# A change to a kernel

A Trainium2 kernel in raw Bass. Each change is traced through the code before it is run; then its result is given, and at the end why.

## The inputs

From the reference program:

~~~python
kernel_name = 'mk_xattn_seq_d4_seqx_r4_6b6b76'
~~~

The reference program's inputs, by name, type and shape:

~~~text
x: float32 [32, 128, 512]
ctx_2048: float32 [32, 128, 512]
mask_Bx1xSxS2_ff0: float32 [32, 1, 128, 128]
mask_BxS2_bf1: bool [32, 128]
L0_xattn_Wq: float32 [512, 512]
L0_xattn_bq: float32 [512]
L0_xattn_Wk: float32 [512, 128]
L0_xattn_bk: float32 [128]
L0_xattn_Wv: float32 [512, 128]
L0_xattn_bv: float32 [128]
L0_xattn_Wo: float32 [512, 512]
L0_xattn_bo: float32 [512]
L0_xattn_gamma: float32 [512]
L0_xattn_beta: float32 [512]
L1_xattn_Wg: float32 [64, 128]
L1_xattn_bg: float32 [64]
L1_xattn_Wtheta: float32 [64, 128]
L1_xattn_btheta: float32 [64]
L1_xattn_Wphi: float32 [64, 128]
L1_xattn_bphi: float32 [64]
L1_xattn_Wz: float32 [128, 64]
L1_xattn_bz: float32 [128]
L1_xattn_gamma: float32 [128]
L1_xattn_beta: float32 [128]
L2_xattn_ln1_w: float32 [512]
L2_xattn_ln1_b: float32 [512]
L2_xattn_ln2_w: float32 [512]
L2_xattn_ln2_b: float32 [512]
L2_xattn_maa_x: float32 [512]
L2_xattn_maa_w1: float32 [512, 160]
L2_xattn_maa_w2: float32 [5, 32, 512]
L2_xattn_maa_stack: float32 [1, 5, 512]
L2_xattn_time_decay: float32 [512]
L2_xattn_td_w1: float32 [512, 64]
L2_xattn_td_w2: float32 [64, 512]
L2_xattn_u: float32 [32, 16, 1]
L2_xattn_Wr: float32 [512, 512]
L2_xattn_Wk: float32 [512, 512]
L2_xattn_Wv: float32 [512, 512]
L2_xattn_Wg: float32 [512, 512]
L2_xattn_Wo: float32 [512, 512]
L2_xattn_gn_w: float32 [512]
L2_xattn_gn_b: float32 [512]
L2_xattn_ffn_maa_k: float32 [512]
L2_xattn_ffn_maa_r: float32 [512]
L2_xattn_Wfk: float32 [512, 512]
L2_xattn_Wfr: float32 [512, 512]
L2_xattn_Wfv: float32 [512, 512]
L3_xattn_ln1_w: float32 [512]
L3_xattn_ln1_b: float32 [512]
L3_xattn_q_w: float32 [512, 512]
L3_xattn_q_b: float32 [512]
L3_xattn_k_w: float32 [512, 512]
L3_xattn_k_b: float32 [512]
L3_xattn_v_w: float32 [512, 512]
L3_xattn_v_b: float32 [512]
L3_xattn_cproj_w: float32 [512, 512]
L3_xattn_cproj_b: float32 [512]
L3_xattn_ln2_w: float32 [512]
L3_xattn_ln2_b: float32 [512]
L3_xattn_fc_w: float32 [512, 2048]
L3_xattn_fc_b: float32 [2048]
L3_xattn_proj_w: float32 [2048, 512]
L3_xattn_proj_b: float32 [512]
~~~

## The kernel

This version passes the check below. Parts that the changes do not touch are left out, as marked.

~~~python
from contextlib import ExitStack
import numpy as np
import concourse.bass as bass
from concourse import mybir
F32 = mybir.dt.float32
U32 = mybir.dt.uint32
U8 = mybir.dt.uint8
ALU = mybir.AluOpType
ACT = mybir.ActivationFunctionType
AX = mybir.AxisListType
B, T, D = 32, 128, 512
P = 128
KC = D // P
G = 4
NG = B // G
TOK = G * T
# ... lines 17 to 25 left out
    def __init__(self, reg, mult=1, add=0):
        self.reg, self.mult, self.add = reg, mult, add
# ... lines 28 to 31 left out
    def exists(self):
        return self.reg is not None or self.add >= 0
class Signal:
    def __init__(self, sem, per):
        self.sem, self.per, self.seen = sem, per, 0
    def up(self, n=1):
        self.seen += n
        return self.sem, n
    def __call__(self, turn, k):
        turn = turn if isinstance(turn, Turn) else Turn(turn)
        return self.sem, turn.times(self.per, self.per + k)
    def all(self, turn):
        return self(turn, self.per)
    def last(self, turn):
        return self(turn, (self.seen - 1) % self.per + 1)
    def before(self, turn, k=None):
        turn = turn if isinstance(turn, Turn) else Turn(turn)
        return self(turn + -1, self.per if k is None else k)
class Ring:
    def __init__(self, items, filled, emptied, banks=RING):
        assert len(items) % banks == 0, len(items)
        self.at = {name: n for n, (name, _) in enumerate(items)}
        self.who = [who for _, who in items]
        self.filled, self.emptied, self.banks = filled, emptied, banks
        self.nth = [self.who[:n + 1].count(w) for n, w in enumerate(self.who)]
    def bank(self, *name):
        return self.at[name] % self.banks
    def ready(self, turn, name, moved=()):
# ... lines 60 to 65 left out
    def full(self, turn, *name):
        return self.filled(turn, self.at[name] + 1)
    def full_before(self, turn, *name):
        return self.filled.before(turn, self.at[name] + 1)
    def out(self, turn, *name):
        n = self.at[name]
        return self.emptied[self.who[n]](turn, self.nth[n])
# ... lines 73 to 76 left out
    def ready(self, turn, name, moved=()):
        return super().ready(turn + self.lag[name[0]], name, moved)
    def full(self, turn, *name):
        return super().full(turn + self.lag[name[0]], *name)
    def out(self, turn, *name):
        return super().out(turn + self.lag[name[0]], *name)
def vec_column(name):
    at = VECS.index(name)
    wide = VECS.index("L3_xattn_fc_b")
    return KC * at if at <= wide else KC * wide + 4 * D // P
def phase_a(nc, dram, stats, kept):
    G = 2
    N = B // G
    TOK = G * T
    NH, KVH, HD = 32, 8, 16
    RH = NH // 2
    WIDE = 2 * HD
    NR = 2 * G
    CI = 64
    SLOTS = [
# ... lines 97 to 103 left out
    ITEMS = {}
    for s in OFF:
# ... lines 106 to 111 left out
        elif s[0] in "qky" or s[:2] == "wy":
            ITEMS[s] = [((s,), "act")]
        elif s[:2] == "pv" or s[0] in "ov":
            ITEMS[s] = [((s,), "dve")]
        else:
            ITEMS[s] = []
    with ExitStack() as ctx:
# ... lines 119 to 125 stand in the diff
        wk, wv = sb("wk", [P, KC, P]), sb("wv", [P, KC, P])
        wgT, wthT, wphT, wzT = sb("wgT", [P, CI]), sb("wthT", [P, 2 * CI]), sb("wphT", [P, 2 * CI]), sb("wzT", [2 * CI, P])
# ... lines 128 to 131 left out
        half, ones = sb("half", [P, 1]), sb("ones", [P, 3 * HD])
# ... lines 133 to 138 left out
        negmax = pair("negmax", [P, RH])
        rec, attT = sb("rec", [P, 2 * T]), pair("attT", [P, KC, T])
        bn, mv = pair("bn", [P, 6]), pair("mv", [P, 2])
        veps, rstd = pair("veps", [P, 1]), pair("rstd", [P, 1])
# ... lines 143 to 148 left out
        pR = ctx.enter_context(nc.psum_tensor("a_pR", [P, RING, 512], F32))
        items = [item for slot in SLOTS for s, _ in slot for item in ITEMS[s]]
        OFF.update({name + g: OFF["th" + g] for name in ("gx", "ph") for g in "01"})
        emptied = {w: sig("emptied_" + w, [i[1] for i in items].count(w)) for w in ("act", "dve")}
        ring = Ring(items, sig("filled", len(items)), emptied)
        loaded_w, loaded_rest, held = sig("loaded_w", 0), sig("loaded_rest", 0), sig("held", 0)
        x_loaded, c_loaded, mask_loaded, k_loaded = sig("x_loaded", 16), sig("c_loaded", 16), sig("mask_loaded", 16), sig("k_loaded", 16 * 32)
# ... lines 156 to 159 left out
        scored, masked, max_found, shifted = (sig(n, NR) for n in ("scored", "masked", "max_found", "shifted"))
        den_inverted = sig("den_inverted", NR)
        xb_ready, var_ready, rstd_ready, whitened, scaled, x1_ready = ([sig(n + str(g), 1) for g in range(G)] for n in
# ... lines 163 to 166 left out
        signals = [ring.filled, emptied["act"], emptied["dve"], x_loaded, c_loaded, mask_loaded, k_loaded, scored, masked, max_found, shifted,
                   den_inverted, cT_stored]
# ... lines 169 to 176 left out
        def full(j, *name):
            return ring.full(when(j, name), *name)
        def out(j, *name):
            return ring.out(when(j, name), *name)
        def take(eng, j, *name):
            eng.wait_ge(*full(j, *name))
            return pR[:, ring.bank(*name), :]
# ... lines 184 to 198 left out
        def skipped(eng, who):
            def skip(at, s):
                mine = [name for name, w in ITEMS[s] if who in (None, w)]
                if mine:
                    n = ring.at[mine[0]]
                    for name in mine if who is None else ():
                        for free in ring.ready(at, name):
                            eng.wait_ge(*free)
                    eng.wait_ge(*(ring.filled(at, n) if who is None else emptied[who](at, ring.nth[n] - 1)))
                    eng.sem_inc(*(ring.filled if who is None else emptied[who]).up(len(mine)))
            return skip
# ... lines 210 to 213 left out
            def wait(value):
                sp.wait_ge(*value)
                sp.sem_inc(held.sem, 1)
# ... lines 217 to 318 left out
            def fill(j, *name, moved=()):
                for wait in ring.ready(when(j, name), name, moved):
                    pe.wait_ge(*wait)
                return pR[:, ring.bank(*name), :]
# ... lines 323 to 341 left out
            def turned(j, s, n):
                pe.wait_ge(*shifted(j, n + 1))
                for b in range(2):
                    bank = fill(j, s, b)
                    for i in range(4):
                        mm = nc.tensor.transpose(bank[:, i * T:i * T + T], S[n % 2][:, 8 * (s[1] == "b") + 4 * b + i, :], ident[:, :])
                    mm.then_inc(*ring.filled.up())
# ... lines 349 to 625 left out
def phase_b(nc, dram, norm, kept):
    G = 2
    N = B // G
    TOK = G * T
    NH, HD = 32, 16
# ... lines 631 to 633 left out
    SLOTS = len(LEVELS) + 2
    STEPS = G * SLOTS
    DM, DD = 32, 64
    LORA = ["k", "w", "v", "r", "g"]
    PAIRS = {"a": ("m0", "m1"), "b": ("m2", "m3")}
    LAG = {"p": 1, "l": 0, "f": -1, "e": -2}
# ... lines 640 to 666 left out
        who = "dve" if name[0] in "mgo" and name != "gn" or name[:2] == "fv" else "act"
# ... lines 668 to 673 left out
    items = [item for kind, step in table for item in fills(kind, step)]
# ... lines 675 to 677 left out
    OUT_SLOTS = 6
# ... lines 679 to 681 left out
        left = {g: {"K": list(range(KC)), "V": list(range(GC))} for g in range(first, first + groups)}
        order = []
        for turn in turns:
# ... lines 685 to 696 left out
    GC, NEARLY = 4, 3
# ... lines 698 to 700 left out
    with ExitStack() as ctx:
        def sb(name, shape, dt=F32):
            return ctx.enter_context(nc.sbuf_tensor("b_" + name, shape, dt))
        def sig(name, per):
            return Signal(ctx.enter_context(nc.semaphore("b_" + name)), per)
        def pair(name, shape, dt=F32):
            return [sb(name + str(i), shape, dt) for i in range(2)]
        W = {n: kept[n] if n in kept else sb("w" + n, [P, KC, D]) for n in ("Wk", "Wv", "Wr", "Wg", "Wo", "Wfk", "Wfr", "Wfv")}
        w1, w2a, w2b = sb("w1", [P, KC, 5 * DM]), sb("w2a", [P, D]), sb("w2b", [G * DM, D])
# ... lines 710 to 712 left out
        half = sb("half", [P, 1])
        state = sb("state", [P, B, 2, KC])
        def col(name, c, j=0):
            at = vec_column(name) + KC * j + c
            return vec[:, at:at + 1]
# ... lines 718 to 727 left out
        usum, s0 = pair("usum", [P, G, NH]), pair("s0", [P, KC, G, HD])
        R, A = sb("R", [P, 2, KC, T]), sb("A", [P, NH, T])
# ... lines 730 to 734 left out
        bn, mv = [sb("bn0", [P, G, 6]), sb("bn1", [P, G, 6])], [sb("mv0", [P, G, 2]), sb("mv1", [P, G, 2])]
        veps, rstd = [sb("veps0", [P, G]), sb("veps1", [P, G])], [sb("rstd0", [P, G]), sb("rstd1", [P, G])]
# ... lines 737 to 747 left out
        pR = ctx.enter_context(nc.psum_tensor("b_pR", [P, RING, 512], F32))
        def ring_of(name, items, banks=2):
# ... lines 750 to 753 left out
        y_loaded, s0_loaded, stored = sig("y_loaded", 32), sig("s0_loaded", 16), sig("stored", 16 * G)
        R_, S_ = ring_of("r", items, banks=RING), ring_of("s", s_items, banks=1)
        wy_normed, x2_ready, x2_saved, x2_back = sig("wy_normed", G), sig("x2_ready", G), sig("x2_saved", 16), sig("x2_back", 16)
        var_ready, rstd_ready, xn_ready, first_set, shifted = ([sig(n + str(i), k) for i in range(2)] for n, k in
                                                               (("var", 1), ("rstd", 1), ("xn", G), ("first", 1), ("shifted", 1)))
# ... lines 759 to 769 left out
        signals = [loaded_w, loaded_k, loaded_v, loaded_f, consts, held, y_loaded, s0_loaded, stored, wy_normed, x2_ready, x2_saved, x2_back, u0_ready, xm_ready, m4_half, decay_ready, tanh_g,
                   ruk_ready, masks_set, r_split, r_moved, k_moved, w_paired, r_joined, s0_spread, own_ready, gn_centred, gn_squared, gn_var, gn_root, gn_ready,
                   z_ready, xk_ready, xr_ready, squared, x4_ready, gn_step] + ln_step + var_ready + rstd_ready + xn_ready + first_set + shifted
        for ring in (R_, S_):
# ... lines 774 to 799 left out
        def fill(pe, ring, psum, turn, *name, moved=()):
            for wait in ring.ready(turn, name, moved):
                pe.wait_ge(*wait)
            return psum[:, ring.bank(*name), :]
        def take(eng, ring, psum, turn, *name):
            eng.wait_ge(*ring.full(turn, *name))
            return psum[:, ring.bank(*name), :]
# ... lines 807 to 818 left out
        def run(eng, scan, project, finish, who="", unit=None):
# ... lines 820 to 867 left out
            def wait(value):
                sp.wait_ge(*value)
                sp.sem_inc(held.sem, 1)
# ... lines 871 to 889 left out
            def store(i):
                for g in range(G):
                    wait(x4_ready(i, g + 1))
                    sp.dma_start(dram["x4"][bass.ds(i.times(G, g), 1), :, :].rearrange("b t d -> t (b d)"), x2[:, g, :])\
                        .then_inc(*stored.up(16))
# ... lines 895 to 908 left out
                for tile, src in ((W["Wv"], dram["x4"][0:GC, :, :].rearrange("b t d -> t b d")), (W["Wg"], dram["L3_xattn_q_w"].rearrange("(k p) n -> p k n", p=P)),
                                  (W["Wk"], dram["k"][0, :, :, :]), (W["Wr"], dram["v"][0:GC, :, :].rearrange("b t d -> t b d")),
                                  (wyg, dram["rows_c"][:, D:].rearrange("p (g d) -> p g d", g=2))):
# ... lines 912 to 1027 left out
            def turned(ring, psum, i, name, src):
                for h in range(2):
                    bank = fill(pe, ring, psum, i, name, h)
                    for m in range(2):
                        for g in range(G):
                            mm = nc.tensor.transpose(bank[:, (m * G + g) * T:(m * G + g + 1) * T],
                                                     src[:, g, (2 * h + m) * P:(2 * h + m + 1) * P], ident[:, :])
                    mm.then_inc(*ring.filled.up())
# ... lines 1036 to 1585 left out
        wrong = {s.sem.name: (s.per, s.seen) for s in signals if s.per and s.seen % s.per}
        assert not wrong, wrong
def phase_c(nc, dram, kept):
# ... lines 1589 to 1610 stand in the diff
        def sb(name, shape, dt=F32):
            return ctx.enter_context(nc.sbuf_tensor("c_" + name, shape, dt))
        def sig(name, per):
            return Signal(ctx.enter_context(nc.semaphore("c_" + name)), per)
        def pair(name, shape):
            return [sb(name + str(i), shape) for i in range(2)]
        W = {"q_w": kept["Wg"], "cproj_w": sb("cproj_w", [P, KC, D])}
        fc_w, proj_w = sb("fc_w", [P, KC, 4 * D]), sb("proj_w", [P, FC, D])
        vec, ident = kept["vec"], kept["ident"]
# ... lines 1620 to 1636 stand in the diff
        k_loaded, v_loaded, mask_loaded = sig("k_loaded", 16), sig("v_loaded", 16), sig("mask_loaded", 16)
# ... lines 1638 to 1646 stand in the diff
        def col(name, c):
            at = vec_column(name) + c
            return vec[:, at:at + 1]
        def when(j, name):
            return j + (1 - LAG[name[0]])
        def full(j, *name):
            return ring.full(when(j, name), *name)
        def out(j, *name):
            return ring.out(when(j, name), *name)
        def take(eng, j, *name):
            eng.wait_ge(*full(j, *name))
            return pR[:, ring.bank(*name), :]
        def run(eng, step, skip):
            def turn(i, static):
                for s in TABLE:
                    if not static or 0 <= i.add + LAG[s] < NG:
                        step(i + LAG[s], s, int(s[1:]) if s[1:].isdigit() else 0)
                    else:
                        skip(i + 1, s)
            turn(Turn(None, add=-1), True)
# ... lines 1667 to 1683 stand in the diff
                sp.sem_inc(s.sem, s.per)
            def wait(value):
                sp.wait_ge(*value)
                sp.sem_inc(held.sem, 1)
# ... lines 1688 to 1691 left out
            def load_v(j):
                if (j + -1).exists():
                    wait(full(j + -1, "p%d" % (NU - 1)))
                sp.dma_start(v_tm[:, :, :], v_v[:, bass.ds(j.times(G), G), :]).then_inc(*v_loaded.up(16))
            def load_mask(j):
                sp.dma_start(mask_u8[:, :], m_v[:, bass.ds(j.times(TOK), TOK)]).then_inc(*mask_loaded.up(16))
# ... lines 1698 to 1704 stand in the diff
            def turn(i, static):
                def has(j):
# ... lines 1707 to 1720 stand in the diff
                        wait(res_ready(i + 1, g + 1))
                        load_rows(i + 2, g)
            for ready in x_loaded + [k_loaded, v_loaded]:
# ... lines 1724 to 1736 left out
        def _(pe):
            def fill(j, *name, needs=()):
                at, n = when(j, name), ring.at[name] - RING
                last = {ring.who[n]: (at if n >= 0 else at + -1, ring.nth[n])}
                for other in needs:
                    turn, n = when(j, other), ring.at[other]
                    who, per = ring.who[n], emptied[ring.who[n]].per
# ... lines 1744 to 1748 left out
            def turned(j, s, src):
                for c in range(KC):
                    bank = fill(j, s, c)
                    for g in range(G):
                        mm = nc.tensor.transpose(bank[:, g * T:g * T + T], src[:, g, c * P:c * P + P], ident[:, :])
                    mm.then_inc(*ring.filled.up())
            def linear(j, s, w, at, src, moved):
                bank = fill(j, s, needs=[(moved, KC - 1)])
                for c in range(KC):
                    mm = nc.tensor.matmul(bank, w[:, c, at * P:at * P + P], src[:, c, :], start=(c == 0), stop=(c == KC - 1))
                mm.then_inc(*ring.filled.up())
# ... lines 1760 to 1769 stand in the diff
                    c, pair_ = divmod(n, 2)
                    if n == 0:
                        pe.wait_ge(*k_loaded(j, 16))
# ... lines 1773 to 1788 left out
                elif s[0] == "p":
                    c, pair_ = divmod(n, 2)
# ... lines 1791 to 1802 left out
                elif s[0] == "o":
                    pe.wait_ge(loaded_att.sem, loaded_att.seen)
                    bank = fill(j, s, needs=[("p%d" % (NU - 2 + n // 2),)])
                    for c in range(KC):
                        mm = nc.tensor.matmul(bank, attT[:, c, n * T:n * T + T], W["cproj_w"][:, c, :], start=(c == 0), stop=(c == KC - 1))
# ... lines 1808 to 1821 stand in the diff
                bank = take(act, j, *name)
                nc.scalar.activation(dst, bank, func, **kw).then_inc(*emptied["act"].up())
            def step(j, s, n):
                if s[0] == "q":
                    act.wait_ge(*(scored(j, 2 * n - 2) if n >= 2 else scored.before(j)))
# ... lines 1827 to 1833 stand in the diff
                elif s[0] == "t":
                    if n >= 2:
                        act.wait_ge(*full(j, "p%d" % (n - 2)))
                    elif (j + -1).exists():
# ... lines 1838 to 1851 stand in the diff
            def statistics(j, which, g):
                k = 2 * (which * G + g)
                nc.vector.bn_stats(bn[:, g, :], x[:, g, :]).then_inc(*stats_step.up())
                dve.wait_ge(*stats_step(j, k + 1))
                dve.sem_inc(held.sem, 1)
                nc.vector.bn_aggr(mv[:, g, :], bn[:, g, :]).then_inc(*stats_step.up())
                dve.wait_ge(*stats_step(j, k + 2))
# ... lines 1859 to 1872 stand in the diff
                    nc.vector.tensor_scalar(limit[:, :], mask_u8[:, :], 2.0, -1.0, ALU.mult, ALU.add).then_inc(*limit_sign.up())
                    dve.wait_ge(*limit_sign(j, 1))
                    nc.vector.tensor_scalar(limit[:, :], limit[:, :], FMAX, None, ALU.mult).then_inc(*limit_ready.up())
                elif s[0] == "s":
                    pair_ = n % 2
# ... lines 1878 to 1884 left out
                    nc.vector.scalar_tensor_tensor(out=S[n % 2][:, :, :].rearrange("p (r b) t -> p r (b t)", b=2), in0=pS[:, :, at],
                                                   scalar=float(np.float32(1) / np.sqrt(HD).astype(np.float32)),
                                                   in1=limit[:, at].unsqueeze(1).to_broadcast([P, P // HD, 2 * T]), op0=ALU.mult, op1=ALU.min)\
                        .then_inc(*masked.up())
                    dve.wait_ge(*masked(j, n + 1))
# ... lines 1890 to 1904 stand in the diff
                    nc.vector.tensor_tensor(x[:, n, :], x[:, n, :], bank, ALU.add).then_inc(*emptied["dve"].up())
# ... lines 1906 to 1922 stand in the diff
            pool.wait_ge(consts.sem, 1)
            def deviation(j, which, g):
                pool.wait_ge(*var_ready(j, which * G + g + 1))
                nc.gpsimd.tensor_tensor(rstd[:, g:g + 1], veps[:, g:g + 1], half[:, 0:1], ALU.pow).then_inc(*rstd_ready.up())
            def step(j, s, n):
# ... lines 1928 to 1937 left out
                elif s[0] == "s":
                    pool.wait_ge(*max_found(j, n + 1))
                    nc.gpsimd.tensor_tensor(S[n % 2][:, :, :], S[n % 2][:, :, :], negmax[n % 2][:, :].unsqueeze(2).to_broadcast([P, UH, T]), ALU.add)\
# ... lines 1941 to 1946 stand in the diff
def phase_norm(nc, dram, stats, norm):
    with ExitStack() as ctx:
        par, mv = ctx.enter_context(nc.sbuf_tensor("n_par", [P, 2], F32)), ctx.enter_context(nc.sbuf_tensor("n_mv", [P, 2], F32))
        half, rstd = ctx.enter_context(nc.sbuf_tensor("n_half", [P, 1], F32)), ctx.enter_context(nc.sbuf_tensor("n_rstd", [P, 1], F32))
        loaded, var_ready, rstd_ready, step = (ctx.enter_context(nc.semaphore("n_" + n)) for n in ("loaded", "var", "rstd", "step"))
        block = ctx.enter_context(nc.Block())
        @block.sync
        def _(sp):
            sp.dma_start(par[:, :], dram["L1_affine"]).then_inc(loaded, 16)
        @block.gpsimd
# ... lines 1957 to 1960 left out
        def _(dve):
# ... lines 1962 to 1969 left out
            nc.vector.tensor_tensor(mv[:, 0:1], mv[:, 0:1], norm[:, 0:1], ALU.mult).then_inc(step, 1)
            dve.wait_ge(step, 3)
            nc.vector.tensor_tensor(norm[:, 1:2], par[:, 1:2], mv[:, 0:1], ALU.subtract).then_inc(step, 1)
            dve.wait_ge(step, 4)
def program(nc, dram):
    with ExitStack() as ctx:
        stats = ctx.enter_context(nc.sbuf_tensor("stats", [P, B * 6], F32))
        norm = ctx.enter_context(nc.sbuf_tensor("norm", [P, 2], F32))
        for n, shape in (("cT", (NG * 2, P, KC, TOK // 2)), ("k", (NG, P, KC, TOK)), ("v", (B, T, D))):
            dram[n] = nc.dram_tensor("mid_" + n, shape, F32, kind="Internal").ap()
# ... lines 1980 to 1988 stand in the diff
    a = {n: np.asarray(v) for n, v in inputs.items()}
# ... lines 1990 to 2014 left out
def kernel(**inputs):
# ... lines 2016 to 2019 left out
    dram = {n: nc.dram_tensor(n, v.shape, mybir.dt.from_np(v.dtype), kind="ExternalInput").ap() for n, v in arrays.items()}
    for n in ("x1", "wy", "x4"):
        dram[n] = nc.dram_tensor("mid_" + n, (B, T, D), F32, kind="Internal").ap()
    dram["out"] = nc.dram_tensor("out", (B, T, D), F32, kind="ExternalOutput").ap()
    program(nc, dram)
    return run(nc, [arrays], core_ids=[0]).results[0]["out"]
~~~

## The check

Each version is built for the chip and then run in the instruction-level simulator with its race detector on. The run must end, and the outputs must be finite and agree with the reference within bounds. A version can fail by a data race, a semaphore race, a deadlock, NaN or inf, wrong values, a read of memory that it has not written, or a refusal by the build. The simulator fills memory that was never written with NaN and refuses most reads of bytes that still belong to an earlier tile.

## Change 1, to the kernel above

~~~diff
--- before.py
+++ after.py
@@ -119,7 +119,7 @@
         def sb(name, shape, dt=F32):
             return ctx.enter_context(nc.sbuf_tensor("a_" + name, shape, dt))
         def sig(name, per):
-            return Signal(ctx.enter_context(nc.semaphore("a_" + name)), per)
+            return Signal(nc.alloc_semaphore(name="a_" + name), per)
         def pair(name, shape):
             return [sb(name + str(i), shape) for i in range(2)]
         wq, wo = sb("wq", [P, KC, D]), sb("wo", [P, KC, D])
@@ -1589,22 +1589,28 @@
     NH, HD = 16, 32
     FC = 4 * D // P
     NU = 2 * KC
+    NF, HALF = FC // 2, TOK // 2
     UH = 2 * (P // HD)
     VEC0 = vec_column("L3_xattn_ln1_w")
-    TABLE = """F0 hb w1 F1 F2 F3 n1 R0 q0 R1 q1 s0 R2 s1 R3 F4 t0 s2 F5 t1 p0 s3 F6 F7 t2 p1
-               q2 R4 s4 R5 t3 p2 s5 q3 R6 R7 t4 p3 s6 F8 F9 t5 p4 s7 F10 F11 t6 p5 R8 R9 t7 p6 R10 p7 R11
-               F12 o0 F13 o1 F14 o2 F15 o3 R12 w2 R13 n2 R14 R15""".split()
-    LAG = {s: 0 if s[0] in "FRh" else 1 for s in TABLE}
+    TABLE = """F0 hb w1 f0 F1 g2 G1 f1 n1 g3 G2 F2 q0 f2 G3 q1 s0 F3 s1 f3 g4 G4 H0 t0 s2 R0 p0 r0 g5 t1 s3 R1 p1 r1 U1
+               q2 F4 t2 f4 G5 g6 s4 p2 q3 F5 t3 f5 G6 g7 s5 p3 H1 R2 s6 r2 t4 p4 R3 s7 r3 U2 t5 p5 F6 t6 f6 G7 p6 F7 t7 f7 g0 p7
+               H2 R4 o0 r4 o1 R5 o2 r5 U3 o3 H3 w2 G0 g1 R6 r6 n2 T0 R7 r7 U0""".split()
+    LAG = {s: 0 if s[0] in "FfRrHhgGU" else 1 for s in TABLE}
+    LAG.update({s: 1 for s in ("g0", "g1", "G0", "U0")})
     ITEMS = {}
     for s in TABLE:
         if s in ("n1", "n2"):
             ITEMS[s] = [((s, c), "act") for c in range(KC)]
         elif s[0] == "t":
             ITEMS[s] = [((s, b), "act") for b in range(2)]
-        elif s[0] in "qF":
+        elif s[0] == "q":
             ITEMS[s] = [((s,), "act")]
-        elif s[0] in "poR":
+        elif s[0] in "po":
             ITEMS[s] = [((s,), "dve")]
+        elif s[0] == "F":
+            ITEMS[s] = [((s, 0), "fc_sum"), ((s, 1), "fc_pair")]
+        elif s[0] == "R":
+            ITEMS[s] = [((s, 0), "proj_sum"), ((s, 1), "proj_pair")]
         else:
             ITEMS[s] = []
     with ExitStack() as ctx:
@@ -1620,17 +1626,19 @@
         rows = kept["wyg"][:, :, :].rearrange("p g d -> p (g d)")
         cproj_b, proj_b = (rows[:, i * D:i * D + D] for i in range(2))
         half, ones = sb("half", [P, 1]), sb("ones", [P, HD])
-        x, res, c_xn = kept["Wv"], sb("res", [P, G, D]), sb("c_xn", [P, G, D])
+        x, res = kept["Wv"], sb("res", [P, G, D])
         xT1, xT2, attT, kT, qT, v_tm = (kept[n] for n in ("Wfk", "Wfr", "Wfv", "Wk", "x1g", "Wr"))
         S, probsT, fcT = pair("S", [P, UH, T]), pair("probsT", [P, UH, T]), pair("fcT", [P, KC, TOK])
         mask_u8, limit = sb("mask_u8", [P, G * T], U8), sb("limit", [P, G * T])
-        negmax, rec = pair("negmax", [P, UH]), sb("rec", [P, 2 * T])
+        negmax = pair("negmax", [P, UH])
+        fc_s, fc_s4 = pair("fc_s", [P, 3, 2, P]), sb("fc_s4", [P, 2, P])
+        ln_t, proj_t, hid_s = sb("ln_t", [P, 3, 2, HALF]), sb("proj_t", [P, 4, 2, HALF]), sb("hid_s", [P, 3, 2, HALF])
         bn, mv = sb("bn", [P, G, 6]), sb("mv", [P, G, 2])
         veps, rstd = sb("veps", [P, G]), sb("rstd", [P, G])
         pS = ctx.enter_context(nc.psum_tensor("c_pS", [P, 4, 512], F32))
         pR = ctx.enter_context(nc.psum_tensor("c_pR", [P, RING, 512], F32))
         items = [item for s in TABLE for item in ITEMS[s]]
-        emptied = {w: sig("emptied_" + w, [i[1] for i in items].count(w)) for w in ("act", "dve")}
+        emptied = {w: sig("emptied_" + w, [i[1] for i in items].count(w)) for w in ("act", "dve", "fc_sum", "fc_pair", "proj_sum", "proj_pair")}
         ring = Ring(items, sig("filled", len(items)), emptied)
         loaded_att, loaded_mlp, held = sig("loaded_att", 0), sig("loaded_mlp", 0), sig("held", 0)
         consts, ones_set = sig("consts", 0), sig("ones_set", 0)
@@ -1638,9 +1646,14 @@
         x_loaded, stored = ([sig(n + str(g), 16) for g in range(G)] for n in ("x_loaded", "stored"))
         limit_sign, limit_ready, xb_ready, res_ready = sig("limit_sign", 1), sig("limit_ready", 1), sig("xb_ready", 1), sig("res_ready", G)
         scored, masked, max_found, shifted, den_inverted = (sig(n, NU) for n in ("scored", "masked", "max_found", "shifted", "den_inverted"))
+        fc_s_step, fc_s_ready, fc_s4_ready = sig("fc_s_step", 2 * NF), sig("fc_s_ready", NF), sig("fc_s4_ready", NF)
+        ln_t_step, proj_t_step, hid_s_step = sig("ln_t_step", 4), sig("proj_t_step", 4 * 4), sig("hid_s_step", 4 * 4)
+        fc_step, fc_done, gelu_done = sig("fc_step", 3 * NF), sig("fc_done", NF), sig("gelu_done", 2 * NF)
+        proj_step, proj_done = sig("proj_step", 5 * NF), sig("proj_done", NF)
         stats_step, var_ready, rstd_ready, whitened = sig("stats_step", 4 * G), sig("var_ready", 2 * G), sig("rstd_ready", 2 * G), sig("whitened", 2 * G)
-        signals = [ring.filled, emptied["act"], emptied["dve"], k_loaded, v_loaded, mask_loaded, limit_sign, limit_ready, xb_ready, res_ready, scored, masked,
-                   max_found, shifted, den_inverted, stats_step, var_ready, rstd_ready, whitened] + x_loaded + stored
+        signals = [ring.filled, fc_s_step, fc_s_ready, fc_s4_ready, ln_t_step, proj_t_step, hid_s_step, fc_step, fc_done, gelu_done, proj_step, proj_done,
+                   k_loaded, v_loaded, mask_loaded, limit_sign, limit_ready, xb_ready, res_ready, scored, masked,
+                   max_found, shifted, den_inverted, stats_step, var_ready, rstd_ready, whitened] + x_loaded + stored + list(emptied.values())
         x_v, v_v = dram["x4"].rearrange("b t d -> t b d"), dram["v"].rearrange("b t d -> t b d")
         m_v = dram["mask_rows"].rearrange("p b t -> p (b t)")
         block = ctx.enter_context(nc.Block())
@@ -1667,17 +1680,24 @@
             with eng.Fori(0, NG - 1) as reg:
                 turn(Turn(reg), False)
             turn(Turn(None, add=NG - 1), True)
-        def skipped(eng, who):
+        def skipped(eng, *whos):
             def skip(at, s):
-                mine = [name for name, w in ITEMS[s] if who in (None, w)]
-                if mine:
-                    n = ring.at[mine[0]]
-                    for name in mine if who is None else ():
+                for name, w in ITEMS[s]:
+                    if not whos:
                         for free in ring.ready(at, name):
                             eng.wait_ge(*free)
-                    eng.wait_ge(*(ring.filled(at, n) if who is None else emptied[who](at, ring.nth[n] - 1)))
-                    eng.sem_inc(*(ring.filled if who is None else emptied[who]).up(len(mine)))
+                        eng.wait_ge(*ring.filled(at, ring.at[name]))
+                        eng.sem_inc(*ring.filled.up())
+                    elif w in whos:
+                        eng.wait_ge(*emptied[w](at, ring.nth[ring.at[name]] - 1))
+                        eng.sem_inc(*emptied[w].up())
             return skip
+        def fc_halves(n):
+            return tuple(fc_w[:, 2 * k:2 * k + 2, n * P:n * P + P] for k in range(2))
+        def part_of(u):
+            return fcT[u // 2 % 2][:, 2 * (u % 2):2 * (u % 2) + 2, :].rearrange("p m n -> p (m n)")
+        def hid_quarter(part, k, h):
+            return fcT[part % 2][:, 2 * k:2 * k + 2, h * HALF:h * HALF + HALF]
         @block.sync
         def _(sp):
             for s in signals:
@@ -1698,7 +1718,8 @@
             def load_rows(j, g):
                 sp.dma_start(x[:, g, :], x_v[:, bass.ds(j.times(G, g), 1), :].rearrange("t b d -> t (b d)")).then_inc(*x_loaded[g].up(16))
             def store(j, g):
-                wait(out(j, "R%d" % (3 * G + g)))
+                for bank in range(2):
+                    wait(out(j, "R%d" % (NF - 2 + g % 2), bank))
                 sp.dma_start(dram["out"][bass.ds(j.times(G, g), 1), :, :].rearrange("b t d -> t (b d)"), res[:, g, :]).then_inc(*stored[g].up(16))
             def weight(signal, tile, name):
                 sp.dma_start(tile[:, :, :], dram["L3_xattn_" + name].rearrange("(k p) n -> p k n", p=P)).then_inc(*signal.up(16))
@@ -1707,14 +1728,14 @@
                     return not static or 0 <= j.add < NG
                 if has(i):
                     store(i, 0)
-                    store(i, 1)
+                    store(i, 2)
                 if has(i + 2):
                     load_k(i + 2)
                     load_v(i + 2)
                     wait(limit_sign(i + 1, 1))
                     load_mask(i + 2)
                 if has(i):
-                    store(i, 2)
+                    store(i, 1)
                     store(i, 3)
                 if has(i + 2):
                     for g in range(G):
@@ -1760,10 +1781,10 @@
             def step(j, s, n):
                 if s == "n1":
                     pe.wait_ge(*whitened(j, G))
-                    turned(j, s, c_xn)
+                    turned(j, s, attT)
                 elif s == "n2":
                     pe.wait_ge(*whitened(j, 2 * G))
-                    turned(j, s, c_xn)
+                    turned(j, s, xT1)
                 elif s[0] == "q":
                     linear(j, s, W["q_w"], n, xT1, "n1")
                 elif s[0] == "s":
@@ -1808,14 +1829,57 @@
                     mm.then_inc(*ring.filled.up())
                 elif s[0] == "F":
                     pe.wait_ge(loaded_mlp.sem, loaded_mlp.seen)
-                    linear(j, s, fc_w, n, xT2, "n2")
+                    fc_products(j, s, n)
+                elif s[0] == "f":
+                    fc_sums(j, n)
                 elif s[0] == "R":
-                    part, g = divmod(n, G)
-                    bank = fill(j, s, needs=[("F%d" % (KC * part + KC - 1),)])
-                    for m in range(KC):
-                        mm = nc.tensor.matmul(bank, fcT[part % 2][:, m, g * T:g * T + T], proj_w[:, KC * part + m, :], start=(m == 0), stop=(m == KC - 1))
-                    mm.then_inc(*ring.filled.up())
-            run(pe, step, skipped(pe, None))
+                    proj_products(j, s, n)
+                elif s[0] == "r":
+                    proj_sums(j, n)
+            def product(bank, at, w, src, start=False, stop=False):
+                for k in range(2):
+                    mm = nc.tensor.matmul(bank[:, at * HALF:at * HALF + HALF], w[:, k, :], src[:, k, :], start=start and k == 0, stop=stop and k == 1,
+                                          skip_group_check=True)
+                return mm
+            def fc_products(j, s, u):
+                first, second = fill(j, s, 0), fill(j, s, 1)
+                left, turn = fc_halves(2 * u)[0], fc_s[u % 2]
+                pe.wait_ge(*ln_t_step(j, 4))
+                product(first, 0, left, xT2[:, 0:2, 0:HALF], start=True)
+                pe.wait_ge(*fc_s_ready(j, u + 1))
+                product(first, 1, turn[:, 1, :, :], ln_t[:, 1, :, :], stop=True).then_inc(*ring.filled.up())
+                product(second, 0, turn[:, 0, :, :], ln_t[:, 0, :, :], start=True)
+                product(second, 1, turn[:, 2, :, :], xT2[:, 0:2, HALF:], stop=True).then_inc(*ring.filled.up())
+            def fc_sums(j, u):
+                s = "F%d" % u
+                first, second = (pR[:, ring.bank(s, b), :] for b in range(2))
+                pe.wait_ge(*fc_s4_ready(j, u + 1))
+                pe.wait_ge(*fc_step(j, 3 * u + 1))
+                product(second, 0, fc_s4, xT2[:, 2:4, HALF:])
+                product(second, 1, fc_halves(2 * u + 1)[1], ln_t[:, 2, :, :], stop=True)
+                pe.wait_ge(*fc_step(j, 3 * u + 3))
+                product(first, 0, fc_halves(2 * u)[1], xT2[:, 2:4, 0:HALF], stop=True).then_inc(*fc_done.up())
+            def proj_products(j, s, v):
+                first, second = fill(j, s, 0), fill(j, s, 1)
+                part, g = divmod(v, 2)
+                own = slice(g * T, g * T + T)
+                pe.wait_ge(*hid_s_step(j, 4 * part + 4))
+                pe.wait_ge(*proj_t_step(j, 4 * part + 4))
+                product(first, 0, hid_quarter(part, 0, 0)[:, :, own], proj_w[:, KC * part:KC * part + 2, 0:HALF], start=True)
+                product(first, 1, hid_s[:, 1, :, own], proj_t[:, 1, :, :], stop=True).then_inc(*ring.filled.up())
+                product(second, 0, hid_s[:, 0, :, own], proj_t[:, 0, :, :], start=True)
+                product(second, 1, hid_quarter(part, 0, 1)[:, :, own], proj_t[:, 2, :, :], stop=True).then_inc(*ring.filled.up())
+            def proj_sums(j, v):
+                s = "R%d" % v
+                first, second = (pR[:, ring.bank(s, b), :] for b in range(2))
+                part, g = divmod(v, 2)
+                own = slice(g * T, g * T + T)
+                pe.wait_ge(*proj_step(j, 5 * v + 3))
+                product(second, 0, hid_s[:, 2, :, own], proj_w[:, KC * part + 2:KC * part + 4, HALF:])
+                product(second, 1, hid_quarter(part, 1, 1)[:, :, own], proj_t[:, 3, :, :], stop=True)
+                pe.wait_ge(*proj_step(j, 5 * v + 5))
+                product(first, 0, hid_quarter(part, 1, 0)[:, :, own], proj_w[:, KC * part + 2:KC * part + 4, 0:HALF], stop=True).then_inc(*proj_done.up())
+            run(pe, step, skipped(pe))
         @block.scalar
         def _(act):
             def drain(j, dst, *name, func=ACT.Identity, **kw):
@@ -1827,7 +1891,7 @@
                     drain(j, qT[:, n % 2, :], s, bias=col("L3_xattn_q_b", n))
                 elif s in ("n1", "n2"):
                     if (j + -1).exists():
-                        act.wait_ge(*(full(j + -1, "q3") if s == "n1" else full(j + -1, "F15")))
+                        act.wait_ge(*(full(j + -1, "n2", KC - 1) if s == "n1" else fc_done(j + -1, NF)))
                     ln, dst = ("L3_xattn_ln1_", xT1) if s == "n1" else ("L3_xattn_ln2_", xT2)
                     for c in range(KC):
                         drain(j, dst[:, c, :], s, c, bias=col(ln + "b", c), scale=col(ln + "w", c))
@@ -1838,14 +1902,16 @@
                         act.wait_ge(*full(j + -1, "p%d" % (n + NU - 2)))
                     for b in range(2):
                         drain(j, probsT[n % 2][:, 4 * b:4 * b + 4, :].rearrange("p h t -> p (h t)"), s, b, func=ACT.Exp)
-                elif s[0] == "F":
-                    part = n // KC
-                    if part >= 2:
-                        act.wait_ge(*full(j, "R%d" % (G * (part - 1) - 1)))
-                    elif (j + -1).exists():
-                        act.wait_ge(*full(j + -1, "R%d" % (G * (part + 3) - 1)))
-                    drain(j, fcT[part % 2][:, n % KC, :], s, func=ACT.Gelu_apprx_tanh, bias=col("L3_xattn_fc_b", n))
-            run(act, step, skipped(act, "act"))
+                elif s[0] == "f":
+                    part = part_of(n)
+                    bank = pR[:, ring.bank("F%d" % n, 0), :]
+                    def gelu(src, lo, hi, chunk):
+                        return nc.scalar.activation(part[:, lo * HALF:hi * HALF], src, ACT.Gelu_apprx_tanh, bias=col("L3_xattn_fc_b", 2 * n + chunk))
+                    act.wait_ge(*out(j, "F%d" % n, 1))
+                    gelu(bank[:, 0:HALF], 0, 1, 0).then_inc(*emptied["fc_sum"].up())
+                    gelu(part[:, HALF:2 * HALF], 1, 2, 0).then_inc(*gelu_done.up())
+                    gelu(part[:, 2 * HALF:], 2, 4, 1).then_inc(*gelu_done.up())
+            run(act, step, skipped(act, "act", "fc_sum"))
         @block.vector
         def _(dve):
             nc.vector.memset(half[:, :], -0.5).then_inc(*consts.up())
@@ -1859,14 +1925,14 @@
                 nc.vector.tensor_scalar(veps[:, g:g + 1], mv[:, g, 1:2], 1e-5, None, ALU.add).then_inc(*var_ready.up())
             def whiten(j, which, g):
                 dve.wait_ge(*rstd_ready(j, which * G + g + 1))
-                nc.vector.tensor_scalar(c_xn[:, g, :], x[:, g, :], mv[:, g, 0:1], rstd[:, g:g + 1], ALU.subtract, ALU.mult).then_inc(*whitened.up())
+                nc.vector.tensor_scalar((xT1 if which else attT)[:, g, :], x[:, g, :], mv[:, g, 0:1], rstd[:, g:g + 1], ALU.subtract, ALU.mult).then_inc(*whitened.up())
             def step(j, s, n):
                 if s == "w1":
                     for g in range(G):
                         dve.wait_ge(*x_loaded[g](j, 16))
                         statistics(j, 0, g)
                     if (j + -1).exists():
-                        dve.wait_ge(*full(j + -1, "n2", KC - 1))
+                        dve.wait_ge(*full(j + -1, "o3"))
                     for g in range(G):
                         whiten(j, 0, g)
                     dve.wait_ge(*mask_loaded(j, 16))
@@ -1890,15 +1956,12 @@
                     nc.vector.tensor_reduce(negmax[n % 2][:, :], S[n % 2][:, :, :], AX.X, ALU.max, negate=True).then_inc(*max_found.up())
                 elif s[0] == "p":
                     c, pair_ = divmod(n, 2)
-                    if n:
-                        dve.wait_ge(*out(j, "p%d" % (n - 1)))
-                    elif (j + -1).exists():
-                        dve.wait_ge(*full(j + -1, "o3"))
-                    bank = take(dve, j, s)
-                    nc.vector.reciprocal(rec[:, :], bank[:, 2 * T:4 * T]).then_inc(*den_inverted.up())
+                    if n == 0:
+                        dve.wait_ge(*full(j, "n1", KC - 1))
+                    bank, dst = take(dve, j, s), attT[:, c, 2 * pair_ * T:2 * pair_ * T + 2 * T]
+                    nc.vector.reciprocal(dst, bank[:, 2 * T:4 * T]).then_inc(*den_inverted.up())
                     dve.wait_ge(*den_inverted(j, n + 1))
-                    nc.vector.tensor_tensor(attT[:, c, 2 * pair_ * T:2 * pair_ * T + 2 * T], bank[:, 0:2 * T], rec[:, :], ALU.mult)\
-                        .then_inc(*emptied["dve"].up())
+                    nc.vector.tensor_tensor(dst, dst, bank[:, 0:2 * T], ALU.mult).then_inc(*emptied["dve"].up())
                 elif s[0] == "o":
                     dve.wait_ge(*xb_ready(j, 1))
                     bank = take(dve, j, s)
@@ -1906,17 +1969,81 @@
                     dve.wait_ge(*out(j, s))
                     statistics(j, 1, n)
                     if n == 0:
-                        dve.wait_ge(*full(j, "n1", KC - 1))
+                        dve.wait_ge(*full(j, "q3"))
                     else:
                         whiten(j, 1, n - 1)
                 elif s == "w2":
                     whiten(j, 1, G - 1)
-                elif s[0] == "R":
-                    part, g = divmod(n, G)
-                    dve.wait_ge(*(out(j, "R%d" % (n - G)) if part else res_ready(j, g + 1)))
-                    bank = take(dve, j, s)
-                    nc.vector.tensor_tensor(res[:, g, :], res[:, g, :], bank, ALU.add).then_inc(*emptied["dve"].up())
-            run(dve, step, skipped(dve, "dve"))
+                elif s == "T0":
+                    if (j + -1).exists():
+                        dve.wait_ge(*fc_done(j + -1, NF))
+                    dve.wait_ge(*out(j, "n2", KC - 1))
+                    (b11, b12), (b21, b22) = ([xT2[:, 2 * k:2 * k + 2, h * HALF:h * HALF + HALF] for h in range(2)] for k in range(2))
+                    nc.vector.tensor_tensor(ln_t[:, 0, :, :], b12, b11, ALU.subtract).then_inc(*ln_t_step.up())
+                    dve.wait_ge(*ln_t_step(j, 1))
+                    nc.vector.tensor_tensor(ln_t[:, 1, :, :], b22, ln_t[:, 0, :, :], ALU.subtract).then_inc(*ln_t_step.up())
+                    nc.vector.tensor_tensor(b12, b22, b12, ALU.subtract).then_inc(*ln_t_step.up())
+                    dve.wait_ge(*ln_t_step(j, 2))
+                    nc.vector.tensor_tensor(ln_t[:, 2, :, :], b21, ln_t[:, 1, :, :], ALU.subtract).then_inc(*ln_t_step.up())
+                elif s[0] == "H":
+                    (a11, a21), (a12, a22) = ([hid_quarter(n, k, h) for h in range(2)] for k in range(2))
+                    dve.wait_ge(*gelu_done(j, 4 * n + 4))
+                    if n:
+                        dve.wait_ge(*proj_done(j, 2 * n))
+                    elif (j + -1).exists():
+                        dve.wait_ge(*proj_done(j + -1, NF))
+                    nc.vector.tensor_tensor(hid_s[:, 0, :, :], a21, a22, ALU.add).then_inc(*hid_s_step.up())
+                    dve.wait_ge(*hid_s_step(j, 4 * n + 1))
+                    nc.vector.tensor_tensor(hid_s[:, 1, :, :], hid_s[:, 0, :, :], a11, ALU.subtract).then_inc(*hid_s_step.up())
+                    nc.vector.tensor_tensor(a21, a11, a21, ALU.subtract).then_inc(*hid_s_step.up())
+                    dve.wait_ge(*hid_s_step(j, 4 * n + 2))
+                    nc.vector.tensor_tensor(hid_s[:, 2, :, :], a12, hid_s[:, 1, :, :], ALU.subtract).then_inc(*hid_s_step.up())
+                elif s[0] == "F":
+                    part, step_ = part_of(n), 3 * n
+                    if n >= 4:
+                        dve.wait_ge(*proj_done(j, 2 * (n // 2) - 2))
+                    elif (j + -1).exists():
+                        dve.wait_ge(*proj_done(j + -1, 2 * (n // 2) + 6))
+                    dve.wait_ge(*full(j, s, 0))
+                    first = pR[:, ring.bank(s, 0), :]
+                    second = take(dve, j, s, 1)
+                    corner = part[:, 3 * HALF:]
+                    common = part[:, 2 * HALF:3 * HALF]
+                    nc.vector.tensor_reduce(corner, second.rearrange("p (a n) -> p n a", a=2), AX.X, ALU.add).then_inc(*fc_step.up())
+                    nc.vector.tensor_reduce(common, first.rearrange("p (a n) -> p n a", a=2), AX.X, ALU.add).then_inc(*fc_step.up())
+                    dve.wait_ge(*fc_step(j, step_ + 2))
+                    nc.vector.tensor_tensor(corner, corner, common, ALU.add).then_inc(*fc_step.up())
+                elif s[0] == "f":
+                    second, part = pR[:, ring.bank("F%d" % n, 1), :], part_of(n)
+                    dve.wait_ge(*fc_step(j, 3 * n + 3))
+                    dve.wait_ge(*fc_done(j, n + 1))
+                    nc.vector.tensor_tensor(part[:, HALF:3 * HALF].rearrange("p (a n) -> p a n", a=2), second.rearrange("p (a n) -> p a n", a=2),
+                                            part[:, 2 * HALF:3 * HALF].unsqueeze(1).to_broadcast([P, 2, HALF]), ALU.add).then_inc(*emptied["fc_pair"].up())
+                elif s[0] in "Rr":
+                    v, g = n, n % 2
+                    first, second = (pR[:, ring.bank("R%d" % v, b), :] for b in range(2))
+                    blocks = res[:, :, :].rearrange("p g (a n) -> p (g a) n", a=2)
+                    left, corner = blocks[:, 2 * g, :], blocks[:, 2 * g + 5, :]
+                    middle = blocks[:, 2 * g + 1:2 * g + 5:3, :]
+                    if s[0] == "R":
+                        if v >= 2:
+                            dve.wait_ge(*out(j, "R%d" % (v - 2), 0))
+                        else:
+                            dve.wait_ge(*res_ready(j, g + 3))
+                        dve.wait_ge(*full(j, s, 1))
+                        nc.vector.tensor_reduce(first[:, HALF:], first.rearrange("p (a n) -> p n a", a=2), AX.X, ALU.add).then_inc(*proj_step.up())
+                        nc.vector.tensor_tensor(corner, corner, second[:, 0:HALF], ALU.add).then_inc(*proj_step.up())
+                        dve.wait_ge(*proj_step(j, 5 * v + 2))
+                        nc.vector.tensor_tensor(corner, corner, second[:, HALF:], ALU.add).then_inc(*proj_step.up())
+                        dve.wait_ge(*proj_step(j, 5 * v + 1))
+                        nc.vector.tensor_tensor(middle, middle, first[:, HALF:].unsqueeze(1).to_broadcast([P, 2, HALF]), ALU.add).then_inc(*proj_step.up())
+                        dve.wait_ge(*proj_step(j, 5 * v + 3))
+                        nc.vector.tensor_tensor(corner, corner, first[:, HALF:], ALU.add).then_inc(*proj_step.up())
+                    else:
+                        dve.wait_ge(*proj_done(j, v + 1))
+                        nc.vector.tensor_tensor(middle, middle, second.rearrange("p (a n) -> p a n", a=2), ALU.add).then_inc(*emptied["proj_pair"].up())
+                        nc.vector.tensor_tensor(left, left, first[:, 0:HALF], ALU.add).then_inc(*emptied["proj_sum"].up())
+            run(dve, step, skipped(dve, "dve", "fc_pair", "proj_pair", "proj_sum"))
         @block.gpsimd
         def _(pool):
             nc.gpsimd.memset(ones[:, :], 1.0).then_inc(*ones_set.up())
@@ -1941,6 +2068,43 @@
                         .then_inc(*shifted.up())
                 elif s[0] == "o":
                     deviation(j, 1, n)
+                elif s[0] == "g":
+                    (a11, a12), (a21, a22) = fc_halves(2 * n), fc_halves(2 * n + 1)
+                    pool.wait_ge(loaded_mlp.sem, loaded_mlp.seen)
+                    if n >= 2:
+                        pool.wait_ge(*full(j, "F%d" % (n - 2), 1))
+                    elif (j + -1).exists():
+                        pool.wait_ge(*full(j + -1, "F%d" % (n + NF - 2), 1))
+                    if n:
+                        pool.wait_ge(*fc_s4_ready(j, n - 1))
+                    elif (j + -1).exists():
+                        pool.wait_ge(*fc_s4_ready(j + -1, NF - 1))
+                    s1, s2, s3 = (fc_s[n % 2][:, k, :, :] for k in range(3))
+                    nc.gpsimd.tensor_tensor(s1, a21, a22, ALU.add).then_inc(*fc_s_step.up())
+                    nc.gpsimd.tensor_tensor(s3, a11, a21, ALU.subtract).then_inc(*fc_s_step.up())
+                    pool.wait_ge(*fc_s_step(j, 2 * n + 1))
+                    nc.gpsimd.tensor_tensor(s2, s1, a11, ALU.subtract).then_inc(*fc_s_ready.up())
+                elif s[0] == "G":
+                    pool.wait_ge(*fc_s_ready(j, n + 1))
+                    if n:
+                        pool.wait_ge(*fc_done(j, n))
+                    elif (j + -1).exists():
+                        pool.wait_ge(*fc_done(j + -1, NF))
+                    nc.gpsimd.tensor_tensor(fc_s4[:, :, :], fc_halves(2 * n)[1], fc_s[n % 2][:, 1, :, :], ALU.subtract).then_inc(*fc_s4_ready.up())
+                elif s[0] == "U":
+                    (b11, b12), (b21, b22) = ([proj_w[:, KC * n + 2 * k:KC * n + 2 * k + 2, h * HALF:h * HALF + HALF] for h in range(2)] for k in range(2))
+                    t1, t2, t3, t4 = (proj_t[:, k, :, :] for k in range(4))
+                    pool.wait_ge(loaded_mlp.sem, loaded_mlp.seen)
+                    if n:
+                        pool.wait_ge(*proj_done(j, 2 * n))
+                    elif (j + -1).exists():
+                        pool.wait_ge(*proj_done(j + -1, NF))
+                    nc.gpsimd.tensor_tensor(t1, b12, b11, ALU.subtract).then_inc(*proj_t_step.up())
+                    nc.gpsimd.tensor_tensor(t3, b22, b12, ALU.subtract).then_inc(*proj_t_step.up())
+                    pool.wait_ge(*proj_t_step(j, 4 * n + 1))
+                    nc.gpsimd.tensor_tensor(t2, b22, t1, ALU.subtract).then_inc(*proj_t_step.up())
+                    pool.wait_ge(*proj_t_step(j, 4 * n + 3))
+                    nc.gpsimd.tensor_tensor(t4, b21, t2, ALU.subtract).then_inc(*proj_t_step.up())
             run(pool, step, lambda at, s: None)
         wrong = {s.sem.name: (s.per, s.seen) for s in signals if s.per and s.seen % s.per}
         assert not wrong, wrong
@@ -1980,9 +2144,12 @@
         def tiles(names, shape):
             return {n: ctx.enter_context(nc.sbuf_tensor("s_" + n, shape, F32)) for n in names}
         kept = {**tiles(("Wfk", "Wfr", "Wfv"), [P, KC, D]), **tiles(("x1g", "wyg"), [P, 2, D])}
+        held_before = nc.snapshot_sems()
         phase_a(nc, dram, stats, kept)
+        spent = nc.allocated_since(held_before)
         kept.update({**tiles(("Wk", "Wr", "Wv", "Wg"), [P, KC, D]), **tiles(("ident",), [P, P]), **tiles(("vec",), [P, dram["vecs"].shape[1]])})
         phase_norm(nc, dram, stats, norm)
+        nc.clear_and_free_semaphores(spent)
         phase_b(nc, dram, norm, kept)
         phase_c(nc, dram, kept)
 def _layout(inputs):
~~~

### Trace

1. Hunks in order.
- phase_a `sig`: semaphores come from `nc.alloc_semaphore`.
- `TABLE`, `LAG`, `ITEMS`: new steps f, r, H, g, G, U, T0. F and R take two ring banks each, owned by `fc_sum`, `fc_pair`, `proj_sum`, `proj_pair`. NF=8, HALF=256.
- Tiles: `c_xn` and `rec` go; `fc_s`, `fc_s4`, `ln_t`, `proj_t`, `hid_s` come.
- Eleven new signals and four new `emptied` signals.
- `skipped`: its waits and one increment per item.
- `store`: waits on both banks of R6 or R7; order 0, 2, 1, 3.
- PE: n1 reads `attT`, n2 reads `xT1`; Strassen-style products and sums.
- ACT: changed n1/n2 waits; three gelu calls per f.
- DVE: whiten writes `attT`/`xT1`; p without `rec`; new T0, H, F, f, R, r.
- Pool: g, G, U.
- `program`: phase_a semaphores cleared and freed after phase_norm.

2. Ring count. n1 4, n2 4, t 16, q 4, p 8, o 4, F 16, R 16 make 72 items. The value of `RING` is left out. `pS` takes 4 of 8 banks, so RING is at most 4, and the old count of 72 was accepted; RING=4 is used below.

3. SBUF. Removed: `c_xn` 8 KiB, `rec` 1 KiB. Added: `fc_s` 2×3 KiB, `fc_s4` 1, `ln_t` 6, `proj_t` 8, `hid_s` 6, together 27 KiB, net +18 KiB. The total needs the `program` tiles and allocator reserve; named tiles give: kept 7×8+2×4=64, `cproj_w` 8, `fc_w` 32, `proj_w` 32, `res` 8, `S`/`probsT` 4×4=16, `fcT` 16, `limit` 2.5, new 27, `stats`/`ident`/`vec` about 2. That is about 208 KiB, near the limit. In bytes: 65536+8192+32768+32768+8192+16384+16384=180224; `mask_u8` 512, `limit` 2048, new 27648, `stats` 768, `ident` 512, `norm` 8, `negmax` 64, `ones` 64 (HD=32, so 128), `bn` 96, small tiles about 70. Sum about 212,080 plus `vec`, whose width is left out. The Trainium skill page "SBUF — State Buffer" gives about 208 KiB usable, 212,992 bytes. Less than 1 KiB remains for `vec` and padding. `vec` holds 16 columns for fc_b plus 4 per vector, a few hundred bytes. It fits narrowly by this count, and the reuse of `attT` and `xT1` matches that margin.

4. Is a bank refilled while a sum step still adds to it? F0 takes banks 0,1, F1 banks 2,3, n1 all four. PE `fill` for n1 waits on `emptied` of F0 and F1 items, raised by DVE f (`fc_pair`, after `fc_done(j, n+1)`) and by the first gelu (`fc_sum`, after `out(j,"F%d",1)`). f0 and f1 precede n1 in every engine's table. F2, q0, f2: q0 takes another bank. R1, p1, r1 and H2, R4, o0, r4: one fill between, three banks live of four. No cycle forms.

5. Accumulation bits in `fc_products`. `first`: start only on the first matmul, so columns 256:512 find clear bits and overwrite. `fc_sums` adds onto set bits, after `fc_step` 3u+1 (DVE read of `second`) and 3u+3. In `proj`, DVE writes `first[:, HALF:]`; PE later touches only `first[:, 0:HALF]` after `proj_step` 5v+5. The sums follow Winograd's form: corner = P5+P7+P1+P6, middle = common+(P5+P3, P7+P4') with `ln_t[2]` = b21−T2, left = P1+P2. Values agree.

6. ACT f, neighbours. Order: `gelu(bank…, 0, 1, 0)`, then in-place gelu on `part[:, HALF:2*HALF]`, then on `part[:, 2*HALF:]`. All follow `out(j,F,1)`, DVE f's completion, which followed `fc_step` 3n+3. Ranges are disjoint. Reader H waits `gelu_done(j, 4n+4)`. H reads a11 = `fcT[..][:, 0:2, 0:HALF]`, including `part[:, 0:HALF]`, written by the first gelu, which raises `emptied["fc_sum"]`, not `gelu_done`. Later ACT instructions' increments follow it on a FIFO queue; the Trainium skill page "PSUM — Partial Sum Buffer" calls the ScalarE queue strict FIFO, which gives issue order. For part 0, `hid_quarter(0,0,0)` covers chunks 0:2, unit u=0, whose first gelu is also covered that way before H0. Cross-check: F2's fill waits, via ring, on earlier items, and DVE takes p banks later. After f1, n1 fills wait on `fc_sum` of F0 and F1, and DVE F2 waits `full(F2)`, so H0's inputs are closed. H1 reads f2, f3: F3 is followed by t0 (2), R0 (2), and R0's fill reuses F3's banks; DVE R0 waits on it, closing f3. H2 reads f4, f5: items F5.0, F5.1, t3.0, t3.1, p3 reuses F5.0; DVE takes p3 before H1 and H2. H3 reads f7: F7.0, F7.1, t7.0, t7.1, p7 reuses F7.0. Closed.

7. DVE same-engine hazards. F: `corner` WAR against H's reads: guarded through `proj_done`, which follows `hid_s_step` 4. In T0, `b12 = b22 − b12` follows the wait on step 1. In H, `a21` is overwritten while the previous instruction reads only `hid_s[0]`, a11; step 1 read a21 and was waited. In R, `middle` update (step 4) is not waited before r's `middle` add directly, but r waits `proj_done`, after `proj_step` 5v+5, a count that needs all five. For v≥2, R waits `out(R(v-2), 0)`, the `left` add; the `middle` add of r(v−2) raises `proj_pair`, but R(v)'s fill: `full(j,s,1)` follows refills of that bank when at least four items lie between: R0, p0, t1, R1, …, R2 holds; R4, o0, o1, R5, … holds; R6 to next use is via `store` waiting on both banks. For v<2, `res_ready(j, g+3)` covers rows g and g+2 by count.

8. Is `first` of R read by DVE after `full(j,s,1)` only? Count n+1 implies bank 0 too, closed by the counter.

9. `xT1` reuse. whiten(1) overwrites after `full(j,"q3")`. ACT n1 waits `full(j-1,"n2",3)`. `attT`: w1 waits `full(j-1,"o3")`; p0 waits `full(j,"n1",3)`. The removed `out(p(n-1))` wait guarded only `rec`. T0 overwrites `xT2` b12 after `out(n2,3)`; ACT n2 waits `fc_done(j-1, 8)`.

10. Pool lags. g0, g1, G0, U0 run at lag 1, so per j the order is G0? Table tail: g0 … G0 g1 … U0, then next turn g2 G1 g3 G2. `fc_s_ready` order g0, g1, g2: correct. g2 waits `full(F0,1)` and `fc_s4_ready(j,1)`, closing G0's read of `fc_s[0]`. G1 waits `fc_done(j,1)`. g0 waits `fc_s4_ready(j-1,7)` (G6) ; G6 and G7 precede it. `loaded_mlp.seen` is traced after the sync block. G0(j+1) waits `fc_done(j,8)`, from f7, earlier.

11. Semaphore clear. `clear_and_free_semaphores(spent)` comes after phase_norm's block; its code is left out, and the Trainium skill does not say how it orders against phase_b.

12. No printed line yields a certain fault. The riskiest new access is H reading the first gelu's output, closed by ring reuse such as p7's fill waiting on `emptied["fc_sum"]`. Remaining risks are the SBUF margin and the semaphore clear. The forecast is a pass.

Verdict before the run: it passes the check (chance of passing: 57 in 100).

### Result

The version failed with a semaphore race.

~~~text
SemaphoreRace: SP (I-6048) increments semaphore 106:b_y_loaded from 0 to 32 but is not ordered after Pool (I-6044), which cleared it: on hardware the increment may land before that and be discarded.
~~~

## Trying a fix

Step 11 left open how `clear_and_free_semaphores(spent)` is ordered against phase_b. The message answers: Pool's clear (I-6044) has no order before SP's increment of semaphore 106, `b_y_loaded`, from 0 to 32 (I-6048). A repair must make every engine wait for the clear before phase_b uses the freed numbers.

~~~diff
--- before.py
+++ after.py
@@ -2151,4 +2151,5 @@
         phase_norm(nc, dram, stats, norm)
         nc.clear_and_free_semaphores(spent)
+        nc.all_engine_barrier()
         phase_b(nc, dram, norm, kept)
         phase_c(nc, dram, kept)
~~~

The barrier follows the clear in Pool's program, so SP cannot reach its increment of `b_y_loaded` until Pool has cleared the number, and the other four engines are held for phase_b's other signals too. It takes no tile space and none of the signals' counts change. The build already succeeded, so the SBUF margin holds. The remaining risk is the new phase_c, which the first fault may have hidden from the run; its waits were traced as closed. Chance of passing: 84 in 100.

The patched version stopped with an error in the simulator.

~~~text
RuntimeError: an output partially overlaps an input of the same instruction, and the engine reads and writes as it goes rather than reading the whole input first, so it would read bytes it has already written. Use disjoint tensors, an exact alias, or a layout whose writes trail its reads.
~~~

### A second try, on top of the first

The first fault is gone: the run now reaches an instruction error that the race hid. The message names no instruction. Two printed forms overlap partly. In DVE R, `tensor_reduce` reads all 512 columns of `first` and writes `first[:, HALF:]`, half its input, starting above the input's start; this is the likelier one. In DVE f, the output `part[:, HALF:3 * HALF]` contains the input `part[:, 2 * HALF:3 * HALF]`. Change 1 added both. A repair needs disjoint operands, exact aliases or a layout whose writes trail its reads. An add of both halves of `first` would take two PSUM inputs, which VectorE cannot, and step 3 leaves under 1 KiB for scratch. So R adds each half straight into `middle` and `corner`, six steps per unit, and f is split in two with a wait, four steps.

~~~diff
--- before.py
+++ after.py
@@ -1649,6 +1649,6 @@
         fc_s_step, fc_s_ready, fc_s4_ready = sig("fc_s_step", 2 * NF), sig("fc_s_ready", NF), sig("fc_s4_ready", NF)
         ln_t_step, proj_t_step, hid_s_step = sig("ln_t_step", 4), sig("proj_t_step", 4 * 4), sig("hid_s_step", 4 * 4)
-        fc_step, fc_done, gelu_done = sig("fc_step", 3 * NF), sig("fc_done", NF), sig("gelu_done", 2 * NF)
-        proj_step, proj_done = sig("proj_step", 5 * NF), sig("proj_done", NF)
+        fc_step, fc_done, gelu_done = sig("fc_step", 4 * NF), sig("fc_done", NF), sig("gelu_done", 2 * NF)
+        proj_step, proj_done = sig("proj_step", 6 * NF), sig("proj_done", NF)
         stats_step, var_ready, rstd_ready, whitened = sig("stats_step", 4 * G), sig("var_ready", 2 * G), sig("rstd_ready", 2 * G), sig("whitened", 2 * G)
         signals = [ring.filled, fc_s_step, fc_s_ready, fc_s4_ready, ln_t_step, proj_t_step, hid_s_step, fc_step, fc_done, gelu_done, proj_step, proj_done,
@@ -1855,8 +1855,8 @@
                 first, second = (pR[:, ring.bank(s, b), :] for b in range(2))
                 pe.wait_ge(*fc_s4_ready(j, u + 1))
-                pe.wait_ge(*fc_step(j, 3 * u + 1))
+                pe.wait_ge(*fc_step(j, 4 * u + 1))
                 product(second, 0, fc_s4, xT2[:, 2:4, HALF:])
                 product(second, 1, fc_halves(2 * u + 1)[1], ln_t[:, 2, :, :], stop=True)
-                pe.wait_ge(*fc_step(j, 3 * u + 3))
+                pe.wait_ge(*fc_step(j, 4 * u + 3))
                 product(first, 0, fc_halves(2 * u)[1], xT2[:, 2:4, 0:HALF], stop=True).then_inc(*fc_done.up())
             def proj_products(j, s, v):
@@ -1875,8 +1875,8 @@
                 part, g = divmod(v, 2)
                 own = slice(g * T, g * T + T)
-                pe.wait_ge(*proj_step(j, 5 * v + 3))
+                pe.wait_ge(*proj_step(j, 6 * v + 3))
                 product(second, 0, hid_s[:, 2, :, own], proj_w[:, KC * part + 2:KC * part + 4, HALF:])
                 product(second, 1, hid_quarter(part, 1, 1)[:, :, own], proj_t[:, 3, :, :], stop=True)
-                pe.wait_ge(*proj_step(j, 5 * v + 5))
+                pe.wait_ge(*proj_step(j, 6 * v + 6))
                 product(first, 0, hid_quarter(part, 1, 0)[:, :, own], proj_w[:, KC * part + 2:KC * part + 4, 0:HALF], stop=True).then_inc(*proj_done.up())
             run(pe, step, skipped(pe))
@@ -2000,5 +2000,5 @@
                     nc.vector.tensor_tensor(hid_s[:, 2, :, :], a12, hid_s[:, 1, :, :], ALU.subtract).then_inc(*hid_s_step.up())
                 elif s[0] == "F":
-                    part, step_ = part_of(n), 3 * n
+                    part, step_ = part_of(n), 4 * n
                     if n >= 4:
                         dve.wait_ge(*proj_done(j, 2 * (n // 2) - 2))
@@ -2016,8 +2016,10 @@
                 elif s[0] == "f":
                     second, part = pR[:, ring.bank("F%d" % n, 1), :], part_of(n)
-                    dve.wait_ge(*fc_step(j, 3 * n + 3))
+                    dve.wait_ge(*fc_step(j, 4 * n + 3))
                     dve.wait_ge(*fc_done(j, n + 1))
-                    nc.vector.tensor_tensor(part[:, HALF:3 * HALF].rearrange("p (a n) -> p a n", a=2), second.rearrange("p (a n) -> p a n", a=2),
-                                            part[:, 2 * HALF:3 * HALF].unsqueeze(1).to_broadcast([P, 2, HALF]), ALU.add).then_inc(*emptied["fc_pair"].up())
+                    common = part[:, 2 * HALF:3 * HALF]
+                    nc.vector.tensor_tensor(part[:, HALF:2 * HALF], second[:, 0:HALF], common, ALU.add).then_inc(*fc_step.up())
+                    dve.wait_ge(*fc_step(j, 4 * n + 4))
+                    nc.vector.tensor_tensor(common, common, second[:, HALF:], ALU.add).then_inc(*emptied["fc_pair"].up())
                 elif s[0] in "Rr":
                     v, g = n, n % 2
@@ -2032,11 +2034,12 @@
                             dve.wait_ge(*res_ready(j, g + 3))
                         dve.wait_ge(*full(j, s, 1))
-                        nc.vector.tensor_reduce(first[:, HALF:], first.rearrange("p (a n) -> p n a", a=2), AX.X, ALU.add).then_inc(*proj_step.up())
+                        nc.vector.tensor_tensor(middle, middle, first[:, 0:HALF].unsqueeze(1).to_broadcast([P, 2, HALF]), ALU.add).then_inc(*proj_step.up())
                         nc.vector.tensor_tensor(corner, corner, second[:, 0:HALF], ALU.add).then_inc(*proj_step.up())
-                        dve.wait_ge(*proj_step(j, 5 * v + 2))
+                        dve.wait_ge(*proj_step(j, 6 * v + 2))
                         nc.vector.tensor_tensor(corner, corner, second[:, HALF:], ALU.add).then_inc(*proj_step.up())
-                        dve.wait_ge(*proj_step(j, 5 * v + 1))
+                        dve.wait_ge(*proj_step(j, 6 * v + 3))
                         nc.vector.tensor_tensor(middle, middle, first[:, HALF:].unsqueeze(1).to_broadcast([P, 2, HALF]), ALU.add).then_inc(*proj_step.up())
-                        dve.wait_ge(*proj_step(j, 5 * v + 3))
+                        nc.vector.tensor_tensor(corner, corner, first[:, 0:HALF], ALU.add).then_inc(*proj_step.up())
+                        dve.wait_ge(*proj_step(j, 6 * v + 5))
                         nc.vector.tensor_tensor(corner, corner, first[:, HALF:], ALU.add).then_inc(*proj_step.up())
                     else:
~~~

Every DVE output in F, f, R and r is now disjoint from its inputs or an exact alias of one, and each add has one PSUM input. PE adds to `second` after count 6v+3 and to `first` after 6v+6, so every DVE read precedes it. Each F is followed by its f before the next F, so four steps per unit stay in order. No tile is added. The sums are equal up to rounding. Other races in the new phase_c may still be hidden. Chance of passing: 76 in 100.

The patched version passed the check.

The run confirms both repairs together; the patched version was not run on a chip. The barrier cures the race, and the operand changes remove the overlap that the simulator refused. The R and f hunks ran only together, so neither is proven needed alone. R gives up its single shared sum, and f its single add. Of "each add has one PSUM input", F's `corner` plus `common` has none. Of "every DVE read precedes it", r reads `first[:, 0:HALF]` after `proj_done`, which follows PE's add.

## Why change 1 failed

Two rules decide the case. An increment by the next user of a cleared semaphore must be ordered after the clear, as the message says; the Trainium skill page "Trainium Architecture — The Big Picture" agrees that engines run in parallel and synchronize only through semaphores. The kernel before the change had no such call in `program`.

A chip would be exposed too: by the message the increment can be discarded, so waits on `y_loaded` would fall short and likely hang (not run).

The second rule comes from the second message: in adds and reductions such as these, an output may be disjoint from an input or an exact alias of it, and a partial overlap needs writes that trail the reads. Counted element by element, both forms read column `n` of the shared half before or as they write it. The runs therefore do not show which one was refused, nor that a chip would get wrong values. Before the change, ACT wrote each F bank to `fcT` and R added a whole bank to `res[:, g, :]` in place, so the MLP steps had no partial overlap.

The trace in hindsight. Step 11 reached the line and stopped because the call's code is left out. It never asked which signals inherit the freed ids, or which engine touches them first.

The printed code gave both leads. No block or wait stands between the clear and `phase_b`, and phase_b allocates its signals at once. phase_c's SP body opens with `for s in signals:` and `sp.sem_inc(s.sem, s.per)`, ahead of its printed waits, and phase_b keeps a `signals` list of the same kind. phase_b's own opening lines are left out, so that the reported increment is of this form is inferred.

Step 12 kept the clear only as a remaining risk and forecast a pass without settling its order. Its statement that no printed line yields a certain fault is false, since the simulator refuses a printed operand overlap, and its list of remaining risks leaves that overlap out. The counts of steps 1 to 3 hold on recount: 11 signals, 72 items, about 212,080 bytes.

The trace named no operand overlap either. Step 5 noted that DVE writes `first[:, HALF:]`, but checked only the accumulation bits, the order against PE and the sums. Steps 6 and 7 checked in-place work and hazards between instructions, not the output of one instruction against its own inputs.

To carry over. When a change clears and frees semaphores for reuse, find the next allocations that take those ids and each engine's first increment of them or wait on them, and check that a wait, a barrier or an intervening block orders each of these after the clear. Then compare each new instruction's output range with its own inputs: disjoint is plain, and so is an exact alias in adds such as these, and a partial overlap needs proof.
